# A change to a kernel

A Trainium2 kernel in Tile for eight cores. Each change is traced through the code before it is run; then its result is given, and at the end why.

## The inputs

From the reference program:

~~~python
kernel_name = 'mk_cond_resid_d4_seqx_r2_5446cb'
~~~

The reference program's inputs, by name, type and shape, before any split over the cores:

~~~text
x: bfloat16 [32, 128, 2048]
cond_128: bfloat16 [32, 128]
fside_S_0: bfloat16 [128]
L0_cond_weight: bfloat16 [128, 32, 9]
L0_cond_c_weight: bfloat16 [128, 128]
L1_cond_W0: bfloat16 [128, 128]
L1_cond_b0: bfloat16 [128]
L1_cond_W1: bfloat16 [128, 128]
L1_cond_b1: bfloat16 [128]
L1_cond_W2: bfloat16 [128, 8]
L1_cond_b2: bfloat16 [8]
L1_cond_weight: bfloat16 [8, 128, 128, 1]
L1_cond_bias_k: bfloat16 [8, 128]
L2_cond_W0: bfloat16 [128, 128]
L2_cond_b0: bfloat16 [128]
L2_cond_W1: bfloat16 [128, 128]
L2_cond_b1: bfloat16 [128]
L2_cond_W2: bfloat16 [128, 8]
L2_cond_b2: bfloat16 [8]
L2_cond_weight: bfloat16 [8, 128, 128, 1]
L2_cond_bias_k: bfloat16 [8, 128]
L3_cond_weight: bfloat16 [128, 32, 9]
L3_cond_c_weight: bfloat16 [128, 128]
~~~

## The kernel

This version passes the check below.

~~~python
from concourse import mybir
from concourse.libnrt import PhysicalAddress, logical_to_physical_core_id
import concourse.replica_groups as rg
BF = mybir.dt.bfloat16
F32 = mybir.dt.float32
ACT = mybir.ActivationFunctionType
ALU = mybir.AluOpType
AX = mybir.AxisListType
XA = 104
Z_CUTS = [0, 102, 307, 512]
PIECES = [(0, Z_CUTS[k], Z_CUTS[k + 1]) for k in range(3)] + [(b, lo, hi) for b in (1, 2, 3) for lo, hi in ((0, 255), (255, 512))]
EARLY, LATE = ((0,), (1,), (2, 3), (4, 5, 6, 7)), ((0,), (1, 2, 3), (4, 5, 6, 7))
PLAN = [(EARLY, (1, 1, 1, 1))] + [(EARLY, (1, 1, 2, 3))] * 6 + [(LATE, (1, 1, 2)), (LATE, (1, 1, 1))]
JOBS = []
for i, (b, lo, hi) in enumerate(PIECES):
    for cores, n in zip(*PLAN[i]):
        cuts = [lo + (hi - lo) * k // n for k in range(n + 1)]
        JOBS += [(cores, i, b, c0, c1) for c0, c1 in zip(cuts, cuts[1:])]
REMOTE = [j for j, job in enumerate(JOBS) if job[0] != (0,)]
def store_order():
    ready = [0.0, 2.9, 7.6, 12.6, 17.4, 23.0, 28.9, 32.8, 35.9]
    links = {0: (0.0, 0.0), 1: (1.0, 0.002), 3: (1.0, 0.0124), 7: (1.5, 0.021)}
    free = dict.fromkeys(links, 0.0)
    order = []
    for j, (cores, i, b, m0, m1) in enumerate(JOBS):
        lag, rate = links[cores[-1]]
        free[cores[-1]] = max(free[cores[-1]], ready[i]) + rate * (m1 - m0)
        order.append((free[cores[-1]] + lag + 4.0 * (i == 8 and cores == (1, 2, 3)), i, cores, j))
    return [t[-1] for t in sorted(order)]
ENG = mybir.EngineType
def input_shard_spec():
    b = ("core_a", "core_b", "hbm")
    return {"x": (b, None, None), "cond_128": (b, None)}
def kernel(tc, ins, outs):
    nc = tc.nc
    out = outs[0]
    NB = 4
    with (
        tc.sbuf_pool(name="const", bufs=1) as cp,
        tc.sbuf_pool(name="work", bufs=2) as wp,
        tc.psum_pool(name="psm", bufs=8) as psm,
        nc.allow_non_contiguous_dma(reason="small transposed loads"),
    ):
      with tc.manual_schedule(engines={ENG.PE, ENG.DVE, ENG.Activation, ENG.Pool, ENG.SP}):
        V_, A_ = "V", "A"
        cT = cp.tile([128, NB], BF, name="cT")
        W0 = [cp.tile([128, 128], BF, name=f"W0_{l}") for l in (0, 1)]
        W1 = [cp.tile([128, 128], BF, name=f"W1_{l}") for l in (0, 1)]
        KW = [cp.tile([128, 8, 128], BF, name=f"KW_{l}") for l in (0, 1)]
        br0 = [cp.tile([1, 128], BF, name=f"br0_{l}") for l in (0, 1)]
        br1 = [cp.tile([1, 128], BF, name=f"br1_{l}") for l in (0, 1)]
        bk = [cp.tile([128, 128], BF, name=f"bk_{l}") for l in (0, 1)]
        W2 = cp.tile([128, 2, 8], BF, name="W2")
        b2 = cp.tile([1, 2, 8], BF, name="b2")
        b2x = cp.tile([1, 2, 128], BF, name="b2x")
        W2x = cp.tile([128, 2, 128], BF, name="W2x")
        h2p = cp.tile([128, 24], BF, name="h2p")
        onep = cp.tile([1, 24], BF, name="onep")
        craw = [cp.tile([128, 288], BF, name=f"craw{i}") for i in range(2)]
        cw = [cp.tile([128, 128], BF, name=f"cw{i}") for i in range(2)]
        frow = cp.tile([1, 128], BF, name="frow")
        xs = [cp.tile([128, 2048], BF, name=f"x{b}") for b in range(NB)]
        ident = cp.tile([128, 128], BF, name="ident")
        ones = cp.tile([1, 128], BF, name="ones")
        onesm = cp.tile([128, 128], BF, name="onesm")
        warm = cp.tile([128, 512], BF, name="warm")
        dummy = cp.tile([128, 8], F32, name="dummy")
        wpad = [cp.tile([128, 16, 32], BF, name=f"wpad{i}") for i in range(2)]
        E = cp.tile([128, 2, 4, 16], BF, name="E")
        xp = [cp.tile([128, 4, 514], BF, name=f"xp{i}") for i in range(2)]
        x3 = [cp.tile([128, 4, 514], BF, name=f"x3{i}") for i in range(2)]
        yt = [cp.tile([128, 4, 512], BF, name=f"y{i}") for i in range(2)]
        eyes = cp.tile([128, 32], BF, name="eyes")
        R = cp.tile([128, 16], BF, name="R")
        irep = cp.tile([128, 4, 128], BF, name="irep")
        TT = [cp.tile([128, 12, 128], BF, name=f"TT{i}") for i in range(2)]
        VB = cp.tile([128, 8], F32, name="VB")
        Z = [cp.tile([128, 2048], BF, name=f"z{b}") for b in range(NB)]
        L = lambda l, n: ins[f"L{l + 1}_cond_{n}"]
        def load(eng, t, s):
            eng.dma_start(out=t, in_=s)
        nc.vector.memset(ident[:], 0.0)
        nc.vector.memset(warm[:], 0.0)
        nc.vector.memset(dummy[:], 0.0)
        nc.scalar.activation(out=dummy[:, 0:4], in_=dummy[:, 4:8], func=ACT.Gelu)
        row = lambda l, n: L(l, n)[:].unsqueeze(0)
        for t, l, n in ((br0, 0, "b0"), (br0, 1, "b0"), (br1, 0, "b1")):
            load(nc.gpsimd, t[l][:], row(l, n))
        load(nc.gpsimd, craw[0][:], ins["L0_cond_weight"][:, :, :].rearrange("o i t -> o (i t)"))
        load(nc.gpsimd, b2[:, 0, :], row(0, "b2"))
        pair = lambda t: t[:].rearrange("p (l x) -> p l x", x=12)[:, :, 0:4]
        nc.vector.memset(h2p[:], 0.0)
        nc.vector.memset(onep[:], 0.0)
        nc.vector.memset(pair(onep), 1.0)
        nc.vector.memset(ones[:], 1.0)
        nc.vector.memset(onesm[:], 1.0)
        for i in (0, 1):
            nc.vector.memset(wpad[i][:], 0.0)
            nc.vector.memset(bk[i][:], 0.0)
        nc.gpsimd.affine_select(out=ident[:], in_=ident[:], compare_op=ALU.not_equal, fill=1.0, base=0,
                                pattern=[[-1, 128]], channel_multiplier=1)
        for l in (0, 1):
            load(nc.gpsimd, bk[l][0:128:16, :], L(l, "bias_k")[:, :])
        load(nc.sync, cT[:], ins["cond_128"][:, :].rearrange("b d -> d b"))
        for l in (0, 1):
            load(nc.sync, W0[l][:], L(l, "W0")[:, :])
        for l in (0, 1):
            load(nc.sync, W1[l][:], L(l, "W1")[:, :])
        load(nc.sync, br1[1][:], row(1, "b1"))
        for l in (0, 1):
            load(nc.sync, W2[:, l, :], L(l, "W2")[:, :])
        load(nc.sync, b2[:, 1, :], row(1, "b2"))
        kw = lambda l: load(nc.sync, KW[l][:], L(l, "weight")[:, :, :, :].rearrange("k (r j) i one -> (k r) j (i one)", j=8))
        load(nc.sync, xs[0][:, 0:4 * XA], ins["x"][0, :, 0:4 * XA])
        kw(0)
        kw(1)
        load(nc.sync, cw[0][:], ins["L0_cond_c_weight"][:, :])
        load(nc.sync, cw[1][:], ins["L3_cond_c_weight"][:, :])
        load(nc.sync, craw[1][:], ins["L3_cond_weight"][:, :, :].rearrange("o i t -> o (i t)"))
        load(nc.sync, frow[:], ins["fside_S_0"][:].unsqueeze(0))
        load(nc.sync, xs[0][:, 4 * XA:2048], ins["x"][0, :, 4 * XA:2048])
        for b in (1, 2, 3):
            load(nc.sync, xs[b][:], ins["x"][b])
        for t in xp + x3:
            nc.vector.memset(t[:, :, 0:514:513], 0.0)
        with nc.allow_low_precision("exact 0/1 sum"):
            nc.vector.reduce_sum(out=eyes[:], in_=ident[:].rearrange("p (g i) -> p i g", g=4), axis=AX.X)
            nc.vector.reduce_sum(out=R[:], in_=ident[:].rearrange("p (k r) -> p r k", k=8), axis=AX.X)
        held = []
        def evac(e, o, i, bias=None):
            if e == V_:
                if bias is None:
                    nc.vector.tensor_copy(out=o, in_=i)
                else:
                    nc.vector.tensor_scalar(out=o, in0=i, scalar1=bias, scalar2=None, op0=ALU.add)
            elif bias is None:
                nc.scalar.copy(out=o, in_=i)
            else:
                nc.scalar.activation(out=o, in_=i, func=ACT.Identity, bias=bias)
        def fill_a(i, eng=nc.vector):
            eng.tensor_copy(out=wpad[i][:, 3:12, :], in_=craw[i][:].rearrange("o (i t) -> o t i", t=9))
        def fill_b(i, eng=nc.vector):
            eng.tensor_tensor(out=wpad[i][:, 7, :], in0=wpad[i][:, 7, :], in1=eyes[:], op=ALU.add)
        def taps(ps, i, q, ks):
            for k in ks:
                si = 3 - q + 4 * k
                nc.tensor.matmul(ps[:, 128 * k:128 * k + 128], lhsT=wpad[i][:, si:si + 4, :], rhs=ident[:],
                                 start=True, stop=True)
        def taps_out(ps, i, q, e):
            return e, TT[i][:, 3 - q:12 - q:4, :], ps[:, 0:384].rearrange("p (a b) -> p a b", a=3)
        def toeplitz(i, q, e, hold=False):
            ps = psm.tile([128, 512], F32, name="ps_m")
            taps(ps, i, q, range(3))
            args = taps_out(ps, i, q, e)
            held.append(args) if hold else evac(*args)
        cwT = cp.tile([128, 2, 128], BF, name="cwT")
        def context_turn(e):
            ps = psm.tile([128, 512], F32, name="ps_m")
            for i in (0, 1):
                nc.tensor.matmul(ps[:, 128 * i:128 * i + 128], lhsT=cw[i][:], rhs=ident[:], start=True, stop=True)
            evac(e, cwT[:].rearrange("d i o -> d (i o)"), ps[:, 0:256])
        def context_side():
            ps = psm.tile([128, 512], F32, name="ps_m")
            nc.tensor.matmul(ps[:, 0:8], lhsT=frow[:], rhs=ones[:, 0:8], start=True, stop=False)
            return ps
        def context_acc(ps):
            for i in (0, 1):
                nc.tensor.matmul(ps[:, 4 * i:4 * i + 4], lhsT=cwT[:, i, :], rhs=cT[:], start=False, stop=(i == 1))
        def groups(n, sizes=None):
            if sizes is None:
                sizes = (4,) if n <= 128 else (2, 2) if n <= 256 else (1, 1, 1, 1)
            return [list(range(sum(sizes[:i]), sum(sizes[:i + 1]))) for i in range(len(sizes))]
        def conv(b, i, src, dst, m0, m1, engs, gs=range(4), sizes=None):
            n = m1 - m0
            for gi, ql in enumerate(groups(n, (2, 1, 1) if 128 < n <= 256 else sizes)):
                if gi not in gs:
                    continue
                ps = psm.tile([128, 512], F32, name="ps_m")
                for s, q in enumerate(ql):
                    for j in (-1, 0, 1):
                        for g in range(4):
                            sl = slice(32 * g, 32 * g + 32)
                            nc.tensor.matmul(ps[sl, s * n:s * n + n], lhsT=TT[i][:, 4 * j - q + 7, sl],
                                             rhs=src[:, g, 1 + m0 + j:1 + m1 + j], start=(j == -1), stop=(j == 1))
                evac(engs[gi % len(engs)], dst[:, ql[0]:ql[-1] + 1, m0:m1],
                     ps[:, 0:len(ql) * n].rearrange("p (q m) -> p q m", m=n), bias=VB[:, 4 * i + b:4 * i + b + 1])
        def stage_0(b, m0, m1, engs, **kw):
            conv(b, 0, xp[b % 2], yt[b % 2], m0, m1, engs, **kw)
        def stage_3(b, m0, m1, engs, **kw):
            conv(b, 1, x3[b % 2], Z[b][:].rearrange("c (m q) -> c q m", q=4), m0, m1, engs, **kw)
        def quads(w, src, a0, a1, gs=range(4), sizes=None):
            n = a1 - a0
            for gi, gl in enumerate(groups(n, sizes)):
                if gi not in gs:
                    continue
                ps = psm.tile([128, 512], F32, name="ps_m")
                for s, g in enumerate(gl):
                    for p in range(4):
                        nc.tensor.matmul(ps[32 * p:32 * p + 32, s * n:s * n + n], lhsT=w[:, 32 * g:32 * g + 32],
                                         rhs=src[:, p, a0:a1], start=True, stop=True)
                yield gl, ps
        def stage_T(b, a0, a1, engs, gs=range(4), hold=False):
            n = a1 - a0
            for gi, (gl, ps) in enumerate(quads(ident, xs[b][:].rearrange("c (m p) -> c p m", p=4), a0, a1, gs)):
                args = (engs[gi % len(engs)], xp[b % 2][:, gl[0]:gl[-1] + 1, 1 + a0:1 + a1],
                        ps[:, 0:len(gl) * n].rearrange("p (g m) -> p g m", m=n))
                if hold:
                    held.append(args)
                else:
                    evac(*args)
        def stage_M(b, a0, a1, engs, mid=None):
            n = a1 - a0
            for gi, (gl, ps) in enumerate(quads(MT[:, b, :], yt[b % 2], a0, a1, sizes=(1, 1, 1, 1) if n > 128 else None)):
                if mid is not None:
                    mid()()
                e = engs[gi % len(engs)]
                if e == V_ and len(gl) > 1:
                    nc.vector.tensor_tensor(
                        out=x3[b % 2][:, gl[0]:gl[-1] + 1, 1 + a0:1 + a1],
                        in0=ps[:, 0:len(gl) * n].rearrange("p (g m) -> p g m", m=n),
                        in1=U[:, b, gl[0]:gl[-1] + 1].unsqueeze(2).to_broadcast([128, len(gl), n]), op=ALU.add)
                else:
                    for s, g in enumerate(gl):
                        evac(e, x3[b % 2][:, g, 1 + a0:1 + a1], ps[:, s * n:s * n + n], bias=U[:, b, g:g + 1])
        N1T = cp.tile([128, 4, 128], BF, name="N1T")
        A2T = cp.tile([128, 4, 128], BF, name="A2T")
        N1 = cp.tile([128, 4, 128], BF, name="N1")
        MT = cp.tile([128, 4, 128], BF, name="MT")
        UN = cp.tile([128, 4], BF, name="UN")
        U = cp.tile([128, 4, 4], F32, name="U")
        PA = [None, None]
        def maps_mix(l):
            PA[l] = psm.tile([128, 512], F32, name="ps_m")
            for j in range(8):
                nc.tensor.matmul(PA[l][:, 64 * j:64 * j + 64], lhsT=KW[l][:, j, :],
                                 rhs=E[:, l].rearrange("p b r -> p (b r)"), start=True, stop=True)
        def mix(l, b):
            return PA[l][:].rearrange("i (j b r) -> i b r j", j=8, b=4)[:, b]
        split = lambda t: t.rearrange("i (r j) -> i r j", j=8)
        def maps_norm_a(b):
            nc.vector.scalar_tensor_tensor(out=split(N1T[:, b, :]), in0=mix(0, b), scalar=rs[:, b:b + 1],
                                           in1=split(ident[:]), op0=ALU.mult, op1=ALU.add)
        def maps_norm_b(b):
            nc.scalar.activation(out=split(A2T[:, b, :]), in_=mix(1, b), func=ACT.Copy, scale=rs[:, 4 + b:5 + b])
        def maps_turn(b0, b1, e):
            pt = psm.tile([128, 512], F32, name="ps_m")
            n = 128 * (b1 - b0)
            for b in range(b0, b1):
                nc.tensor.matmul(pt[:, 128 * (b - b0):128 * (b - b0) + 128], lhsT=N1T[:, b, :], rhs=ident[:],
                                 start=True, stop=True)
            evac(e, N1[:, b0:b1, :].rearrange("p b i -> p (b i)"), pt[:, 0:n])
        def maps_compose(b0, b1, between=None):
            pm = psm.tile([128, 512], F32, name="ps_m")
            pu = psm.tile([128, 512], F32, name="ps_m")
            n = 128 * (b1 - b0)
            for b in range(b0, b1):
                c = slice(128 * (b - b0), 128 * (b - b0) + 128)
                nc.tensor.matmul(pm[:, c], lhsT=N1[:, b, :], rhs=A2T[:, b, :], start=True, stop=False)
                nc.tensor.matmul(pm[:, c], lhsT=N1[:, b, :], rhs=ident[:], start=False, stop=True)
            if between:
                held.append(pm[:, 0:n])
                between()
            else:
                nc.vector.tensor_copy(out=MT[:, b0:b1, :].rearrange("p b i -> p (b i)"), in_=pm[:, 0:n])
            for b in range(b0, b1):
                nc.tensor.matmul(pu[:, b:b + 1], lhsT=A2T[:, b, :], rhs=abb[:, b:b + 1], start=True, stop=False)
                nc.tensor.matmul(pu[:, b:b + 1], lhsT=ident[:], rhs=abb[:, 4 + b:5 + b], start=False, stop=True)
            nc.vector.tensor_copy(out=UN[:, b0:b1], in_=pu[:, b0:b1])
            return pu
        def maps_u(b0, b1, pu):
            for g in range(4):
                nc.tensor.matmul(pu[:, 16 + 4 * g + b0:16 + 4 * g + b1], lhsT=irep[:, g, :], rhs=UN[:, b0:b1],
                                 start=True, stop=True)
            return lambda: nc.vector.tensor_copy(out=U[:, b0:b1, :].rearrange("p b g -> p g b"),
                                                 in_=pu[:, 16:32].rearrange("p (g b) -> p g b", b=4)[:, :, b0:b1])
        wps = psm.tile([128, 512], F32, name="ps_m")
        def filler(*ns):
            for n in ns:
                nc.tensor.matmul(wps[:, 0:n], lhsT=warm[:, 0:128], rhs=warm[:, 0:n], start=True, stop=True)
        filler(512, 512, 512, 512, 512)
        def mlp_layer(W, br, rhs, h):
            ps = psm.tile([128, 512], F32, name="ps_m")
            for l in (0, 1):
                nc.tensor.matmul(ps[:, 4 * l:4 * l + 4], lhsT=W[l][:], rhs=rhs[l], start=True, stop=False)
                nc.tensor.matmul(ps[:, 4 * l:4 * l + 4], lhsT=br[l][:], rhs=ones[:, 0:4], start=False, stop=True)
            nc.scalar.activation(out=h, in_=ps[:, 0:8].rearrange("p (l b) -> p l b", l=2), func=ACT.Gelu)
        h1 = cp.tile([128, 2, 4], BF, name="h1")
        mlp_layer(W0, br0, [cT[:], cT[:]], h1[:])
        filler(512)
        h2 = pair(h2p)
        mlp_layer(W1, br1, [h1[:, 0, :], h1[:, 1, :]], h2)
        filler(512)
        nc.scalar.activation(out=dummy[:, 0:4], in_=h2[:, 0, :], func=ACT.Exp)
        fill_a(0)
        pst = psm.tile([128, 512], F32, name="ps_m")
        taps(pst, 0, 0, (0,))
        hw = cp.tile([128, 2, 4, 8], BF, name="hw")
        nc.vector.tensor_tensor(out=hw[:], in0=h2.unsqueeze(3).to_broadcast([128, 2, 4, 8]),
                                in1=W2[:].unsqueeze(2).to_broadcast([128, 2, 4, 8]), op=ALU.mult)
        psl = psm.tile([128, 512], F32, name="ps_m")
        pso = psm.tile([128, 512], F32, name="ps_m")
        lv = psl[:, 0:64].rearrange("p (c k) -> p c k", k=8)
        for t, w, eng in ((W2, W2x, nc.vector), (b2, b2x, nc.gpsimd)):
            eng.tensor_copy(out=w[:].rearrange("d l (k r) -> d l k r", k=8),
                            in_=t[:].unsqueeze(3).to_broadcast([t.shape[0], 2, 8, 16]))
        fill_b(0)
        nc.tensor.matmul(psl[:, 0:64], lhsT=onesm[:], rhs=hw[:].rearrange("p l b k -> p (l b k)"), start=True, stop=False)
        nc.tensor.matmul(psl[:, 0:64], lhsT=ones[:], rhs=b2[:].unsqueeze(2).to_broadcast([1, 2, 4, 8]), start=False, stop=True)
        for t, rhs in ((W2x, h2p), (b2x, onep)):
            if t is b2x:
                taps(pst, 0, 0, (2,))
            for l in (0, 1):
                nc.tensor.matmul(pso[:, 0:8], lhsT=t[:, l, :], rhs=rhs[:, 8 * l:8 * l + 8],
                                 start=(t is W2x and l == 0), stop=(t is b2x and l == 1))
        taps(pst, 0, 0, (1,))
        held.append(taps_out(pst, 0, 0, A_))
        stage_T(0, 0, XA, (A_,), hold=True)
        toeplitz(0, 1, V_, hold=True)
        mx = cp.tile([128, 8], F32, name="mx")
        lg = cp.tile([128, 8, 9], F32, name="lg")
        ex = cp.tile([128, 8, 9], F32, name="ex")
        eob = cp.tile([128, 8], BF, name="eob")
        sm = cp.tile([128, 8], F32, name="sm")
        rs = cp.tile([128, 8], F32, name="rs")
        abb = cp.tile([128, 8], BF, name="abb")
        abn = cp.tile([128, 8], F32, name="abn")
        nc.vector.reduce_max(out=mx[:], in_=lv, axis=AX.X)
        nc.vector.tensor_tensor(out=lg[:, :, 0:8], in0=lv, in1=mx[:].unsqueeze(2).to_broadcast([128, 8, 8]), op=ALU.subtract)
        nc.vector.tensor_tensor(out=lg[:, :, 8], in0=pso[:, 0:8], in1=mx[:], op=ALU.subtract)
        nc.scalar.activation(out=ex[:], in_=lg[:], func=ACT.Exp)
        evac(*held[0])
        evac(*held[1])
        nc.vector.tensor_tensor(out=E[:].rearrange("p l b r -> p (l b) r"), in0=ex[:, :, 8:9].to_broadcast([128, 8, 16]),
                                in1=R[:].unsqueeze(1).to_broadcast([128, 8, 16]), op=ALU.mult)
        nc.gpsimd.tensor_copy(out=eob[:], in_=ex[:, :, 8])
        nc.gpsimd.tensor_copy(out=irep[:].rearrange("c g (p o) -> c g p o", p=4),
                              in_=ident[:].rearrange("c (g o) -> c g o", g=4).unsqueeze(2).to_broadcast([128, 4, 4, 32]))
        fill_a(1, nc.gpsimd)
        fill_b(1, nc.gpsimd)
        nc.vector.reduce_sum(out=sm[:], in_=ex[:, :, 0:8], axis=AX.X)
        nc.vector.reciprocal(out=rs[:], in_=sm[:])
        AV, VA = (A_, V_), (V_, A_)
        Y1 = Z_CUTS[2] + 1
        X1 = Y1 + 1
        maps_mix(0)
        evac(*held[2])
        held.clear()
        toeplitz(0, 2, A_)
        maps_mix(1)
        maps_norm_a(0)
        maps_turn(0, 1, V_)
        maps_norm_b(0)
        context_turn(V_)
        toeplitz(0, 3, A_)
        psb = psm.tile([128, 512], F32, name="ps_m")
        for l in (0, 1):
            nc.tensor.matmul(psb[:, 4 * l:4 * l + 4], lhsT=bk[l][:], rhs=eob[:, 4 * l:4 * l + 4], start=True, stop=True)
        pss = context_side()
        def between():
            context_acc(pss)
            nc.vector.tensor_copy(out=VB[:], in_=pss[:, 0:8])
            nc.vector.tensor_tensor(out=abn[:], in0=psb[:, 0:8], in1=rs[:], op=ALU.mult)
            nc.vector.tensor_copy(out=abb[:, 0:4], in_=abn[:, 0:4])
            nc.vector.tensor_tensor(out=abb[:, 4:8], in0=abn[:, 0:4], in1=abn[:, 4:8], op=ALU.add)
            nc.vector.tensor_copy(out=MT[:, 0, :], in_=held.pop())
            stage_0(0, 0, XA - 1, (A_,), sizes=(2, 2))
        pu0 = maps_compose(0, 1, between)
        for q in (0, 1):
            toeplitz(1, q, A_)
        maps_u(0, 1, pu0)()
        stage_M(0, 0, XA - 1, (V_,))
        for q in (2, 3):
            toeplitz(1, q, (V_, A_)[q - 2])
        stage_T(0, XA, X1, VA)
        stage_3(0, 0, XA - 2, AV, sizes=(2, 2))
        stage_0(0, XA - 1, Y1, VA)
        stage_M(0, XA - 1, Y1, AV)
        stage_T(0, X1, 512, VA)
        stage_T(1, 0, 257, VA, gs=(0, 1))
        maps_norm_a(1)
        maps_norm_b(1)
        stage_3(0, Z_CUTS[1], Z_CUTS[2], AV)
        stage_0(0, Y1, 512, VA)
        maps_turn(1, 2, A_)
        stage_T(1, 0, 257, VA, gs=(2, 3))
        pu1 = maps_compose(1, 2)
        stage_M(0, Y1, 512, VA)
        stage_0(1, 0, 256, AV, gs=(0,))
        stage_3(0, Z_CUTS[2], 512, AV)
        maps_u(1, 2, pu1)()
        stage_0(1, 0, 256, AV, gs=(1, 2))
        stage_T(1, 257, 512, VA)
        stage_M(1, 0, 256, VA)
        stage_T(2, 0, 512, VA, gs=(0,))
        stage_0(1, 256, 512, AV, gs=(0,))
        stage_3(1, 0, 255, AV)
        stage_0(1, 256, 512, AV, gs=(1, 2))
        stage_T(2, 0, 512, AV, gs=(1, 2, 3))
        stage_M(1, 256, 512, VA)
        stage_0(2, 0, 256, AV, gs=(0,))
        maps_norm_a(2)
        maps_norm_b(2)
        stage_3(1, 255, 512, AV)
        maps_turn(2, 3, A_)
        stage_0(2, 0, 256, AV, gs=(1, 2))
        pu2 = maps_compose(2, 3)
        stage_T(3, 0, 512, AV, gs=(0, 1))
        maps_u(2, 3, pu2)()
        stage_M(2, 0, 256, VA)
        stage_0(2, 256, 512, AV, gs=(0,))
        stage_3(2, 0, 255, AV)
        maps_norm_a(3)
        maps_norm_b(3)
        stage_0(2, 256, 512, AV, gs=(1, 2))
        stage_T(3, 0, 512, AV, gs=(2, 3))
        stage_M(2, 256, 512, VA)
        maps_turn(3, 4, A_)
        stage_0(3, 0, 256, AV, gs=(0,))
        stage_3(2, 255, 512, AV, gs=(0, 1))
        pu3 = maps_compose(3, 4)
        stage_0(3, 0, 256, AV, gs=(1, 2))
        stage_3(2, 255, 512, AV, gs=(2, 3))
        maps_u(3, 4, pu3)()
        stage_M(3, 0, 256, VA)
        stage_0(3, 256, 512, AV)
        stage_3(3, 0, 255, AV)
        stage_M(3, 256, 512, VA)
        stage_3(3, 255, 512, AV)
        recv = {j: cp.tile([128, len(JOBS[j][0]), 4 * (JOBS[j][4] - JOBS[j][3])], BF, name=f"r{j}") for j in REMOTE}
        outr = out.rearrange("(r b) c n -> b c r n", b=NB)
        with tc.collective(replica_groups=[list(range(8))], shared_outs=[recv[j][:] for j in REMOTE],
                           sems=len(REMOTE)) as cc:
            sem = dict(zip(REMOTE, cc.sems))
            for arm in tc.SwitchCoreId([mybir.EngineType.Pool, mybir.EngineType.SP], n=128):
                r = arm.logical % 8
                tphys = logical_to_physical_core_id(arm.logical - r)
                pa = PhysicalAddress.from_phys(tphys)
                if r == 0:
                    cc.wait_entry_barrier(synchronizes=[recv[REMOTE[0]][:]])
                    for j in store_order():
                        cores, i, b, m0, m1 = JOBS[j]
                        if j in sem:
                            cc.wait_inc(sem[j], sum(8 if c > 3 else 16 for c in cores), acquire=[recv[j][:]])
                            nc.sync.dma_start(out=outr[b, :, cores[0]:cores[-1] + 1, 4 * m0:4 * m1], in_=recv[j][:])
                        else:
                            nc.sync.dma_start(out=out[b, :, 4 * m0:4 * m1], in_=Z[b][:, 4 * m0:4 * m1])
                else:
                    mask = rg.get_dma_mask_from_physical(arm.pa.phys, tphys)
                    for j in REMOTE:
                        cores, i, b, m0, m1 = JOBS[j]
                        if r in cores:
                            cc.remote_dma(recv[j][:, r - cores[0], :], Z[b][:, 4 * m0:4 * m1], remote_sem=sem[j],
                                          pid=pa.pnc, routing_id=pa.rid, dma_engine_mask=mask)
~~~

## The check

Each version is built for the chip and then run in the instruction-level simulator with its race detector on. The run must end, and the outputs must be finite and agree with the reference within bounds. A version can fail by a data race, a semaphore race, a deadlock, NaN or inf, wrong values, a read of memory that it has not written, or a refusal by the build. The simulator fills memory that was never written with NaN and refuses most reads of bytes that still belong to an earlier tile. Tile gives a tile its slot at its first write; tiles of one tag take their slots in the order in which the code first writes them, while other ready work may be reordered; a deadlock over slots is found when the kernel is built.

## Change 1, to the kernel above

~~~diff
--- before.py
+++ after.py
@@ -6,11 +6,11 @@
 ACT = mybir.ActivationFunctionType
 ALU = mybir.AluOpType
 AX = mybir.AxisListType
-XA = 104
-Z_CUTS = [0, 102, 307, 512]
-PIECES = [(0, Z_CUTS[k], Z_CUTS[k + 1]) for k in range(3)] + [(b, lo, hi) for b in (1, 2, 3) for lo, hi in ((0, 255), (255, 512))]
+XA = 206
+Z_CUT = XA - 2
+PIECES = [(0, 0, Z_CUT), (0, Z_CUT, 512)] + [(b, lo, hi) for b in (1, 2, 3) for lo, hi in ((0, 255), (255, 512))]
 EARLY, LATE = ((0,), (1,), (2, 3), (4, 5, 6, 7)), ((0,), (1, 2, 3), (4, 5, 6, 7))
-PLAN = [(EARLY, (1, 1, 1, 1))] + [(EARLY, (1, 1, 2, 3))] * 6 + [(LATE, (1, 1, 2)), (LATE, (1, 1, 1))]
+PLAN = [(EARLY, (1, 1, 2, 3)), (EARLY, (1, 1, 2, 4))] + [(EARLY, (1, 1, 2, 3))] * 4 + [(LATE, (1, 1, 2)), (LATE, (1, 1, 1))]
 JOBS = []
 for i, (b, lo, hi) in enumerate(PIECES):
     for cores, n in zip(*PLAN[i]):
@@ -18,14 +18,14 @@
         JOBS += [(cores, i, b, c0, c1) for c0, c1 in zip(cuts, cuts[1:])]
 REMOTE = [j for j, job in enumerate(JOBS) if job[0] != (0,)]
 def store_order():
-    ready = [0.0, 2.9, 7.6, 12.6, 17.4, 23.0, 28.9, 32.8, 35.9]
+    ready = [0.0, 4.6, 9.6, 14.4, 19.9, 25.8, 29.7, 32.8]
     links = {0: (0.0, 0.0), 1: (1.0, 0.002), 3: (1.0, 0.0124), 7: (1.5, 0.021)}
     free = dict.fromkeys(links, 0.0)
     order = []
     for j, (cores, i, b, m0, m1) in enumerate(JOBS):
         lag, rate = links[cores[-1]]
         free[cores[-1]] = max(free[cores[-1]], ready[i]) + rate * (m1 - m0)
-        order.append((free[cores[-1]] + lag + 4.0 * (i == 8 and cores == (1, 2, 3)), i, cores, j))
+        order.append((free[cores[-1]] + lag + 4.0 * (i == len(PIECES) - 1 and cores == (1, 2, 3)), i, cores, j))
     return [t[-1] for t in sorted(order)]
 ENG = mybir.EngineType
 def input_shard_spec():
@@ -340,8 +340,6 @@
         nc.vector.reduce_sum(out=sm[:], in_=ex[:, :, 0:8], axis=AX.X)
         nc.vector.reciprocal(out=rs[:], in_=sm[:])
         AV, VA = (A_, V_), (V_, A_)
-        Y1 = Z_CUTS[2] + 1
-        X1 = Y1 + 1
         maps_mix(0)
         evac(*held[2])
         held.clear()
@@ -363,30 +361,26 @@
             nc.vector.tensor_copy(out=abb[:, 0:4], in_=abn[:, 0:4])
             nc.vector.tensor_tensor(out=abb[:, 4:8], in0=abn[:, 0:4], in1=abn[:, 4:8], op=ALU.add)
             nc.vector.tensor_copy(out=MT[:, 0, :], in_=held.pop())
-            stage_0(0, 0, XA - 1, (A_,), sizes=(2, 2))
+            stage_0(0, 0, XA - 1, AV)
         pu0 = maps_compose(0, 1, between)
         for q in (0, 1):
             toeplitz(1, q, A_)
         maps_u(0, 1, pu0)()
-        stage_M(0, 0, XA - 1, (V_,))
+        stage_M(0, 0, XA - 1, AV)
         for q in (2, 3):
             toeplitz(1, q, (V_, A_)[q - 2])
-        stage_T(0, XA, X1, VA)
-        stage_3(0, 0, XA - 2, AV, sizes=(2, 2))
-        stage_0(0, XA - 1, Y1, VA)
-        stage_M(0, XA - 1, Y1, AV)
-        stage_T(0, X1, 512, VA)
+        stage_T(0, XA, 512, VA)
+        stage_3(0, 0, Z_CUT, AV)
+        stage_0(0, XA - 1, 512, VA)
         stage_T(1, 0, 257, VA, gs=(0, 1))
+        stage_M(0, XA - 1, 512, AV)
         maps_norm_a(1)
         maps_norm_b(1)
-        stage_3(0, Z_CUTS[1], Z_CUTS[2], AV)
-        stage_0(0, Y1, 512, VA)
+        stage_T(1, 0, 257, VA, gs=(2, 3))
         maps_turn(1, 2, A_)
-        stage_T(1, 0, 257, VA, gs=(2, 3))
+        stage_3(0, Z_CUT, 512, AV)
         pu1 = maps_compose(1, 2)
-        stage_M(0, Y1, 512, VA)
         stage_0(1, 0, 256, AV, gs=(0,))
-        stage_3(0, Z_CUTS[2], 512, AV)
         maps_u(1, 2, pu1)()
         stage_0(1, 0, 256, AV, gs=(1, 2))
         stage_T(1, 257, 512, VA)
~~~

### Trace

1. The hunks in order.
 - Constants: `XA` goes from 104 to 206. `Z_CUTS` becomes `Z_CUT = 204`. `PIECES` falls from 9 to 8 and `PLAN` changes.
 - `store_order`: `ready` has 8 entries, and the literal 8 becomes `len(PIECES) - 1`.
 - `Y1` and `X1` are removed.
 - `between()`: `stage_0(0, 0, XA - 1, AV)` without `sizes=(2, 2)`. It touches tag `ps_m`, `yt[0]`, `xp[0]` and `TT[0]`.
 - Main sequence: `stage_M`, `stage_T`, `stage_3` and `stage_0` of batch 0 are recut from three pieces to two, and a few calls move.
 - Unchanged lines that use `XA`: the two loads of `xs[0]`, and `stage_T(0, 0, XA, (A_,), hold=True)`.

2. Job tables. `PLAN` has 1 + 1 + 4 + 2 = 8 entries, matching `PIECES` and `ready`. Remote jobs number 6 + 7 + 4·6 + 3 + 2 = 42. `sems=len(REMOTE)` and `shared_outs` both follow that count. Piece 1 spans 204..512, and its four-way cuts are 204, 281, 358, 435, 512, so nothing is left uncovered. Each remote core still receives 512 columns per batch in total, so the sum of the `recv` bytes is unchanged. The wait sum depends only on `cores`, which keeps its forms. This closes.

3. Names. `Z_CUTS`, `Y1` and `X1` were used in the removed stage lines. The replacements use `XA`, `Z_CUT` and 512. `AV` is assigned before `between` is called. No dangling name remains.

4. Halo ranges for batch 0.
 - The load brings columns 0..823 of `xs[0]`, and `stage_T(0, 0, 206)` reads exactly m = 0..205. It is meant to fill `xp[0]` columns 1..206.
 - `stage_0(0, 0, 205)` with j = +1 reads `src[:, g, 2:207]`, up to column 206, so that is enough.
 - `stage_M(0, 0, 205)` fills `x3[0]` columns 1..205. `stage_3(0, 0, 204)` reads up to column 205.
 - The second part is `stage_T` 206..512, `stage_0` 205..512, `stage_M` 205..512 and `stage_3` 204..512. The last reads `x3` columns 204..513, and column 513 was zeroed by the memset.
 - The ranges agree.

5. PSUM widths. In `conv` with n = 205 the groups are (2, 1, 1), the largest being 2·205 = 410 fp32, under 512. `stage_M` with n = 205 uses (1, 1, 1, 1). `stage_T` with n = 206 takes `groups(206)`, which gives (2, 2), with 412 fp32 per tile. The parts of 306, 307 and 308 columns use one group per tile. Every output fits one 2 KiB bank, the limit the Trainium skill's PSUM page gives for one matmul output.

6. Held list. Does `stage_T(..., hold=True)` still append one entry? The loop `for gi, (gl, ps) in enumerate(quads(...))` appends once per group. Before, n = 104 gave sizes (4,), hence one tile. Now (2, 2) gives two tiles. The list becomes:
 - `held[0]` = `taps_out(pst, 0, 0, A_)`
 - `held[1]` = `xp[0]` groups 0..1
 - `held[2]` = `xp[0]` groups 2..3
 - `held[3]` = `toeplitz(0, 1, V_, hold=True)`, that is `TT[0][:, 2:11:4, :]`

7. Who drains that list? After the `Exp` come `evac(*held[0])` and `evac(*held[1])`. After `maps_mix(0)` come `evac(*held[2])` and `held.clear()`. All four lines are unchanged. Entries 0, 1 and 2 are evacuated, so all four groups of `xp[0]` are filled. Entry 3 is discarded by `held.clear()`. No later line evacuates it: the later `held.append` is `pm` in `maps_compose`, popped in `between`.

8. Is `TT[0]` at indices 2, 6, 10 written by another line? `taps_out` writes `3 - q:12 - q:4`:
 - q = 0 gives 3, 7, 11
 - q = 1 gives 2, 6, 10
 - q = 2 gives 1, 5, 9
 - q = 3 gives 0, 4, 8
 The calls `toeplitz(0, 2, A_)` and `toeplitz(0, 3, A_)` write the last two sets, and `held[0]` writes the first. `TT` has no memset. Indices 2, 6 and 10 of `TT[0]` are therefore never written by any line.

9. First reader. `between()` runs `stage_0(0, 0, 205, AV)`. Its first group has `ql = [0, 1]`. For s = 0, q = 0 it reads 4j + 7 = 3, 7, 11, which are written. For s = 1, q = 1 and j = -1 it uses `lhsT=TT[i][:, 4 * j - q + 7, sl]` at index -4 - 1 + 7 = 2, which is unwritten. Indices 6 and 10 follow. This depends on no schedule. The const pool has `bufs=1` and `TT` is its own tile, so the bytes were never written and hold the simulator's NaN fill. Uncaught, the NaN would go through PSUM into `yt[0]` and on to the output.

10. Could a slot deadlock be met earlier, at build? The `ps_m` tag has 8 slots.
 - In first-write order: `wps`, two MLP tiles, `pst`, `psl`, `pso`, two `stage_T` tiles, then toeplitz q = 1 as the ninth. The ninth needs a released slot, and the last filler of `wps` precedes it on PE.
 - `PA[0]` and toeplitz 2 find released slots too, since the two MLP tiles are drained by their Gelu.
 - `PA[1]`, the turn, the context turn and toeplitz 3 have the slots of `pst`, `psl`, `pso` and the first `stage_T` tile to draw on. Each of those has its reader earlier in the code.
 - `psb` has the slot of the second `stage_T` tile to draw on, released through `held[2]`. The q = 1 tile has no reader, so its own write is its last access and its slot comes free.
 - In `between`, `PA[0]`, `PA[1]`, `psb`, `pss` and `pm` are live, with three `stage_0` tiles beside them: 8 in all. `pu` then waits for `psb` or `pss`, whose DVE reads come ahead of the stage evacuations.
 No cycle shows.

11. Later moves. `stage_T(1, ...)` fills `xp[1]`, apart from batch 0's `xp[0]`. `maps_u(1, 2, pu1)` still precedes `stage_M(1, 0, 256)`. `maps_turn(1, 2)` follows `maps_norm_a(1)`, and `maps_compose(1, 2)` follows both norms. These close.

12. Weighing. The one fault is certain on every schedule: the q = 1 Toeplitz weights of stage 0 stay in PSUM and are cleared from `held`. It is met at the first `stage_0`, as a matmul reading unwritten SBUF. NaN in the values is the consequence of that same read and ranks just behind as a label. No build refusal or slot cycle was found before it. The forecast is failure by a read of never-written memory.

Verdict before the run: it reads memory that it has not written, or goes out of bounds (chance of passing: 3 in 100).

### Result

The version read memory that it had not written, or went out of bounds.

~~~text
concourse.bass_interp.WorkerFailure: Worker process crashed during simulation: 1 (exit code 1), 2 (exit code 1), 3 (exit code 1), 4 (exit code 1), 5 (exit code 1), 6 (exit code 1), 7 (exit code 1), 8 (exit code 1)
Worker 1 raised RuntimeError: Attempt to read data for sbuf tensor TT0_150 (id: 51) accessed memory that's uninitialized
(The other workers' errors are in this exception's `raised`, and on stderr.)
~~~

## Trying a fix

Steps 6 to 9 found this fault: worker 1's uninitialized sbuf tensor `TT0_150` (id: 51) is `TT[0]`, whose indices 2, 6 and 10 lose their copy at `held.clear()`. The repair must drain every remaining `held` entry there, since two now precede it as the Toeplitz tile.

~~~diff
--- before.py
+++ after.py
@@ -342,5 +342,6 @@
         AV, VA = (A_, V_), (V_, A_)
         maps_mix(0)
-        evac(*held[2])
+        for args in held[2:]:
+            evac(*args)
         held.clear()
         toeplitz(0, 2, A_)
~~~

The loop copies `xp[0]` groups 2 and 3, then the q = 1 weights, before `held.clear()` and before the first `stage_0`. The ninth `ps_m` tile now stays live until that VectorE copy, which waits only for matmuls already issued; `psb`, `pss` and `pm` find slots after it. In `between`, 8 live tiles still fit. The halo ranges and 42 remote jobs recount cleanly, so the remaining risk is a hidden fault in the moved stages or the stores. Chance of passing: 90 in 100.

The patched version passed the check.

The pass confirms the missing copy and the recut ranges, moves and stores in simulation; nothing ran on a chip. The patch cures the fault and gives up no part of the change. The cause's "two now precede it" omits `held[0]`: three entries precede the Toeplitz one, two from `stage_T`. The forecast's "waits only for matmuls already issued" is false: the copy also follows VectorE work such as the write of `E`, which needs `ex` from ScalarE.

## Why change 1 failed

The rule that decides the case comes from the check: a version can fail by a read of memory that it has not written, and this read is refused whichever order the engines run in. Before the change n = 104 gave one held `stage_T` tile, so the fixed index in `evac(*held[2])` met the Toeplitz entry. A chip would be harmed too: by the code, the matmul would multiply by whatever bytes lay there (not run).

The trace in hindsight. Steps 6 to 9 decided it, and the run of the patched version bears them out.

Step 2 is false in "Each remote core still receives 512 columns per batch": the cores with r other than 0 send from `Z[b]` by `cc.remote_dma`, and core 0 stores what arrives in `recv`. Each sends 512 m-positions, 2048 columns, per batch. The unchanged byte sum stands.

The slot doubt of step 10 was settled for the failing version by its build, and for the patched version, where the q = 1 tile has a reader, by the pass. The failing run did not exercise the recut ranges of step 4 and the moves of step 11 past the refused read; the patched version ran through them.

To carry over. When a tile-width constant changes, recount how many entries each `hold=True` call appends to a list that later lines drain by fixed index, and check that every entry whose destination a later line reads is evacuated before the list is cleared.
